# A change to a kernel

A Trainium2 kernel in raw Bass. Each change is traced through the code before it is run; then its result is given, and at the end why.

## The inputs

The reference program's inputs, by name, type and shape:

~~~text
x: float32 [32, 256, 256]
adj: float32 [256, 256]
L0_gnn_w3_w: float32 [256, 512]
L0_gnn_w3_b: float32 [256]
L0_gnn_u3_w: float32 [256, 256]
L0_gnn_u3_b: float32 [256]
L0_gnn_w4_w: float32 [256, 512]
L0_gnn_w4_b: float32 [256]
L0_gnn_w5_w: float32 [256, 512]
L0_gnn_w5_b: float32 [256]
L0_gnn_u5_w: float32 [256, 256]
L0_gnn_u5_b: float32 [256]
L1_gnn_Wq: float32 [256, 256]
L1_gnn_Wk: float32 [256, 256]
L1_gnn_Wv: float32 [256, 256]
L2_gnn_weight: float32 [256, 256]
L2_gnn_bias: float32 [256]
L3_gnn_weight: float32 [256, 256]
L3_gnn_bias: float32 [256]
~~~

## The kernel

This version passes the check below. Parts that the changes do not touch are left out, as marked.

~~~python
from contextlib import ExitStack
import concourse.bass as bass
from concourse import mybir
P = 128
F32 = mybir.dt.float32
F32R = mybir.dt.float32r
ALU = mybir.AluOpType
ACT = mybir.ActivationFunctionType
AX = mybir.AxisListType
EPS = 1e-5
TINY = 1.1754944e-38
class Split:
    def __init__(self, hi, lo):
        self.hi, self.lo = hi, lo
class State:
    def __init__(self, sb, sem, name, full, by_graph):
        self.feat = sb(f"{name}_feat", full)
        self.feat_hi, self.feat_lo = sb(f"{name}_feat_hi", full, F32R), sb(f"{name}_feat_lo", full, F32R)
        self.node_hi, self.node_lo = sb(f"{name}_node_hi", by_graph, F32R), sb(f"{name}_node_lo", by_graph, F32R)
        self.s_feat = sem(f"{name}_s_feat")
        self.s_feat_hi, self.s_feat_lo = sem(f"{name}_s_feat_hi"), sem(f"{name}_s_feat_lo")
        self.s_turned = sem(f"{name}_s_turned")
        self.s_node_hi, self.s_node_lo = sem(f"{name}_s_node_hi"), sem(f"{name}_s_node_lo")
class Lane:
    def __init__(self, sb, psum, sem, name, state, full):
        self.state = state
        self.ps0, self.ps1 = psum(f"{name}_ps0", full), psum(f"{name}_ps1", full)
        self.a_hi, self.a_lo = sb(f"{name}_a_hi", full, F32R), sb(f"{name}_a_lo", full, F32R)
        self.gate = sb(f"{name}_gate", full)
        self.rh_hi, self.rh_lo = sb(f"{name}_rh_hi", full, F32R), sb(f"{name}_rh_lo", full, F32R)
        self.z = sb(f"{name}_z", full)
        self.kept = sb(f"{name}_kept", full)
        self.cand = sb(f"{name}_cand", full)
        self.s_mixed = sem("{}_s_mixed".format(name))
        self.s_a_hi = sem("{}_s_a_hi".format(name))
        self.s_a_lo = sem("{}_s_a_lo".format(name))
        self.s_base = sem("{}_s_base".format(name))
        self.s_reset = sem("{}_s_reset".format(name))
        self.s_r = sem("{}_s_r".format(name))
        self.s_rh = sem("{}_s_rh".format(name))
        self.s_rh_hi = sem("{}_s_rh_hi".format(name))
        self.s_rh_lo = sem("{}_s_rh_lo".format(name))
        self.s_update = sem("{}_s_update".format(name))
        self.s_z = sem("{}_s_z".format(name))
        self.s_kept = sem("{}_s_kept".format(name))
        self.s_cand = sem("{}_s_cand".format(name))
# ... lines 47 to 58 stand in the diff
        self.y_hi, self.y_lo = per_graph(lane.rh_hi), per_graph(lane.rh_lo)
        self.v_hi, self.v_lo = v
        self.rel, self.rel_sq = per_graph(lane.gate), per_graph(lane.z)
        self.rel_hi, self.rel_lo = rel_split
        self.sq_sum = sq_sum
        G, N = sq_sum.shape[1:]
        C = N // P
        self.stats = sb(name + "_stats", [P, G, C, 6])
        self.moments = sb(name + "_moments", [P, G, C, 2])
# ... lines 68 to 86 stand in the diff
        self.s_v = sem(name + "_layer_v")
        self.s_v_hi = sem(name + "_layer_v_hi")
        self.s_v_lo = sem(name + "_layer_v_lo")
        self.s_rel = sem(name + "_layer_rel")
        self.s_masked = sem(name + "_layer_masked")
        self.s_rel_hi = sem(name + "_layer_rel_hi")
        self.s_rel_lo = sem(name + "_layer_rel_lo")
        self.s_rel_sq = sem(name + "_layer_rel_sq")
# ... lines 95 to 106 left out
def build(nc, x, adj, w3_w, w3_b, u3_w, u3_b, w4_w, w4_b, w5_w, w5_b, u5_w, u5_b, wq, wk, wv,
          l2_w, l2_b, l3_w, l3_b, out):
    B, N, D = x.shape
    C = N // P
    G = 2
    T = G * N
    PAIRS = B // G
    assert N == D and C == 2 and T == 512
    LAST = PAIRS - 1
    x_pairs = x.rearrange("(q g) (c p) d -> q p g c d", g=G, p=P)
    x_turnable = x.rearrange("b n d -> (b n) d").rearrange("(t r k) (c q i) -> t q k c r i", r=T // 32, k=32, q=4,
                                                            i=32)
    out_pairs = out.rearrange("(q g) (c p) d -> q p g c d", g=G, p=P)
    with ExitStack() as ctx:
        def sb(name, shape, dt=F32):
            return ctx.enter_context(nc.sbuf_tensor(name, shape, dt))
        def sem(name):
            return ctx.enter_context(nc.semaphore(name))
# ... lines 125 to 133 left out
        wvT = split_matrix("wvT")
        wqk = split_matrix("wqk")
        w2s = split_matrix("w2s")
        w3s = split_matrix("w3s")
        ident = sb("ident", [P, P])
        adj_nat = sb("adj_nat", [P, C, N])
# ... lines 140 to 146 left out
        bias_out = sb("bias_out", [P, 2, C, D])
        deg = sb("deg", [P, C])
        deg_floor = sb("deg_floor", [P, C])
# ... lines 150 to 155 stand in the diff
        state_b = State(sb, sem, "hb", [P, C, T], [P, G, C, D])
        front = Lane(sb, psum, sem, "f", state_f, [P, C, T])
        back = Lane(sb, psum, sem, "b", state_b, [P, C, T])
        def per_graph(t):
# ... lines 160 to 182 stand in the diff
        s_stored = sem("s_stored")
        s_load = {n: sem("s_load_" + n) for n in ("adj", "u3", "w4", "w3", "w5", "u5", "qk", "v", "l23", "bias", "bias_out")}
        s_consts, s_bias, s_halves = sem("s_consts"), sem("s_bias"), sem("s_halves")
# ... lines 186 to 191 stand in the diff
            return 8 * q + 2 * j + g + 1
        def conv(q, j, g=1):
            return 4 * q + 2 * j + g + 1
        prepared = [adjT, u3T, w4T, w34T, w5T, u5T, wvT, wqk, norm_adjT]
        def prep_bank(i):
            ps = (back.ps0, back.ps1)[i // 2 % 2]
            return ps[:, i % 2, :].rearrange("p (c n) -> p c n", c=C)
        def later(n):
            return not (isinstance(n, int) and n == 0)
        block = ctx.enter_context(nc.Block())
        @block.sync
        def _(sp):
            def rows(w):
                return w.rearrange("(c p) d -> p c d", p=P)
            sp.dma_start(adj_nat[:], rows(adj)).then_inc(s_load["adj"], 16)
# ... lines 207 to 210 left out
            sp.dma_start(w5_nat, rows(w5_w)).then_inc(s_load["w5"], 16)
            sp.dma_start(u5_nat, rows(u5_w)).then_inc(s_load["u5"], 16)
            sp.dma_start(wv_nat, rows(wv)).then_inc(s_load["v"], 16)
            sp.dma_start(wq_nat, rows(wq)).then_inc(s_load["qk"], 16)
            sp.dma_start(wk_nat, rows(wk)).then_inc(s_load["qk"], 16)
            sp.dma_start(w2_nat, rows(l2_w)).then_inc(s_load["l23"], 16)
            sp.dma_start(w3s_nat, rows(l3_w)).then_inc(s_load["l23"], 16)
            def load_front(p):
                if not later(p - 1):
                    sp.wait_ge(s_in_turned, upto(0))
                sp.wait_ge(state_f.s_node_lo, upto(2 * p - 2))
                sp.dma_start(x_front[:], x_pairs[p]).then_inc(s_x_front, 16)
            def load_blocks(p):
                if later(p - 1):
                    sp.wait_ge(state_f.s_feat, upto(2 * p - 2))
# ... lines 226 to 246 stand in the diff
        @block.gpsimd
        def _(pool):
            pool.memset(ident[:], 0.0).then_inc(s_consts, 1)
# ... lines 250 to 253 left out
            pool.affine_select(out=ident[:], in_=ident[:], compare_op=ALU.not_equal, fill=1.0, base=0,
                               pattern=[[-1, P]], channel_multiplier=1).then_inc(s_consts, 1)
            def inverse_std(Y, q, j, g):
                pool.wait_ge(Y.s_moments, ln(q, j, g))
# ... lines 258 to 263 stand in the diff
            def body(q):
# ... lines 265 to 305 left out
        def _(pe):
            def product(bank, stationary, moving, start=True, stop=True):
                terms = [(s, m) for (sh, sl), (mh, ml) in zip(stationary, moving)
                         for s, m in ((sh, mh), (sh, ml), (sl, mh))]
                for i, (s, m) in enumerate(terms):
                    last = pe.matmul(bank, s, m, start=start and i == 0, stop=stop and i == len(terms) - 1,
                                     skip_group_check=True)
                return last
            def columns(m, k):
                return [(m.hi[:, c, k * P:(k + 1) * P], m.lo[:, c, k * P:(k + 1) * P]) for c in range(C)]
            def whole(m):
                return [(m.hi[:, c, :], m.lo[:, c, :]) for c in range(C)]
            def graph_columns(hi, lo, g, k):
                return [(hi[:, g, c, k * P:(k + 1) * P], lo[:, g, c, k * P:(k + 1) * P]) for c in range(C)]
            def graph_whole(hi, lo, g):
                return [(hi[:, g, c, :], lo[:, g, c, :]) for c in range(C)]
            def turn_matrix(i, src):
                bank = prep_bank(i)
                for k in range(C):
                    for c in range(C):
                        last = pe.transpose(bank[:, k, c * P:(c + 1) * P], src[:, c, k * P:(k + 1) * P], ident[:])
                last.then_inc(s_prep, 1)
            def query_key_matrix():
                bank = prep_bank(7)
                for k in range(C):
                    for c in range(C):
                        last = pe.matmul(bank[:, k, :], wq_nat[:, c, k * P:(k + 1) * P], wk_nat[:, c, :],
                                         start=c == 0, stop=c == C - 1)
                last.then_inc(s_prep, 1)
            def turn_first(k):
                pe.wait_ge(s_x_front, 16)
                for g in range(G):
                    for c in range(C):
                        last = pe.transpose(front.ps0[:, k, g * N + c * P:g * N + (c + 1) * P],
                                            x_front[:, g, c, k * P:(k + 1) * P], ident[:])
                last.then_inc(s_in_turned, 1)
            def mix(L, n, k, pair=None):
                S = L.state
# ... lines 344 to 348 left out
                for g in range(G):
                    last = product(L.ps1[:, k, g * N:(g + 1) * N],
                                   graph_columns(S.node_hi, S.node_lo, g, k), whole(adjT))
                last.then_inc(L.s_mixed, 1)
            def base(L, n, k, pair=None):
                S = L.state
# ... lines 355 to 366 left out
            def update(L, n, k):
                pe.wait_ge(L.s_r, upto(n, k))
                product(L.ps0[:, k], columns(w34T, k), mixed(L), start=False).then_inc(L.s_update, 1)
            def candidate_mixed(L, n, k):
                pe.wait_ge(L.s_a_lo, upto(n))
                product(L.ps1[:, k], columns(w5T, k), mixed(L), stop=False)
            def candidate_reset(L, n, k):
                pe.wait_ge(L.s_rh_lo, upto(n))
                product(L.ps1[:, k], columns(u5T, k), [(L.rh_hi[:, c], L.rh_lo[:, c]) for c in range(C)],
                        start=False).then_inc(L.s_cand, 1)
            def turn(ps1, g, feat, done):
                for c in range(C):
                    for k in range(C):
                        last = pe.transpose(ps1[:, g, c * D + k * P:c * D + (k + 1) * P],
                                            feat[:, k, g * N + c * P:g * N + (c + 1) * P], ident[:])
                last.then_inc(done, 1)
# ... lines 383 to 412 stand in the diff
                pe.wait_ge(Y.s_v_lo, upto(q, g))
                pe.wait_ge(Y.s_sq_sum, upto(q, g))
                for c in range(C):
                    last = pe.matmul(Y.ps1[:, g, 2 * c:2 * c + 2], Y.sq_sum[:, g, c * P:(c + 1) * P], ones[:],
                                     start=True, stop=True, skip_group_check=True)
                last.then_inc(Y.s_norm, 1)
            def attend(Y, q, g):
                pe.wait_ge(Y.s_v_lo, upto(q, g))
                pe.wait_ge(Y.s_rel_lo, upto(q, g))
                for c in range(C):
                    last = product(Y.ps0[:, g, c * D:(c + 1) * D], graph_columns(Y.rel_hi, Y.rel_lo, g, c),
                                   graph_whole(Y.v_hi, Y.v_lo, g), start=c == 0)
                last.then_inc(Y.s_attended, 1)
            def mix_nodes(Y, q, j, g):
                pe.wait_ge(Y.s_x_lo, conv(q, j, g))
                if j == 0:
                    pe.wait_ge(Y.s_norm_sq, upto(q, g))
                for k in range(C):
                    last = product(Y.ps1[:, g, k * N:(k + 1) * N], graph_columns(Y.x_hi, Y.x_lo, g, k),
                                   whole((adjT, norm_adjT)[j]))
                last.then_inc(Y.s_ax, 1)
            def convolve(Y, q, j, g):
                pe.wait_ge(Y.s_filled, conv(q, j, g))
                pe.wait_ge(Y.s_ax_lo, conv(q, j, g))
                for c in range(C):
                    last = product(Y.ps0[:, g, c * D:(c + 1) * D], graph_columns(Y.y_hi, Y.y_lo, g, c),
                                   whole((w2s, w3s)[j]), start=False)
                last.then_inc(Y.s_conv, 1)
            def body(p, q):
# ... lines 442 to 455 left out
                candidate_reset(back, q, 1)
# ... lines 457 to 470 stand in the diff
                relate(main, q, 0)
# ... lines 472 to 503 left out
            def finish():
# ... lines 505 to 544 left out
                base(front, 2 * LAST + 2, 0)
# ... lines 546 to 573 stand in the diff
                relate(main, LAST - 1, 1)
                attend(main, LAST - 1, 0)
                keys(last_pair, 0, 1)
# ... lines 577 to 619 left out
            pe.wait_ge(s_load["u5"], 16)
            turn_matrix(5, u5_nat)
# ... lines 622 to 628 left out
                candidate_mixed(front, 0, k)
# ... lines 630 to 638 stand in the diff
            for k in range(C):
# ... lines 640 to 660 left out
        def _(act):
            def copy(dst, src):
                return act.activation(dst, src, ACT.Copy)
# ... lines 664 to 690 left out
            def update_gate(L, n, k):
                act.wait_ge(L.s_update, upto(n, k))
                act.activation(L.z[:, k], L.ps0[:, k], ACT.Sigmoid, bias=bias_z[:, k:k + 1]).then_inc(L.s_z, 1)
            def candidate(L, n, k):
                act.wait_ge(L.s_cand, upto(n, k))
                act.activation(L.cand[:, k], L.ps1[:, k], ACT.Tanh, bias=bias_c[:, k:k + 1]).then_inc(L.s_tanh, 1)
            def feat_hi(S, v, k):
                act.wait_ge(S.s_feat, upto(v, k))
                if S is state_b and later(v):
                    act.wait_ge(back.s_base, upto(v - 1))
                copy(S.feat_hi[:, k], S.feat[:, k]).then_inc(S.s_feat_hi, 1)
            def node_hi(S, v, g, turned):
                act.wait_ge(S.s_turned, turned)
                if S is state_b and later(v):
                    act.wait_ge(back.s_mixed, upto(v - 1))
                copy(S.node_hi[:, g].rearrange("p c d -> p (c d)"), front.ps1[:, g]).then_inc(S.s_node_hi, 1)
# ... lines 707 to 714 stand in the diff
                graph_hi(Y.v_hi, Y.ps1[:, g], Y.s_v, upto(q, g), g, Y.s_v_hi)
            def relation_hi(Y, q, g):
                act.wait_ge(Y.s_masked, upto(q, g))
# ... lines 718 to 724 stand in the diff
            def conv_ax_hi(Y, q, j, g):
                graph_hi(Y.y_hi, Y.ps1[:, g], Y.s_ax, conv(q, j, g), g, Y.s_ax_hi)
            def body(p, q):
# ... lines 728 to 743 left out
                reset_gate(front, 2 * p, 0)
# ... lines 745 to 753 stand in the diff
                feat_hi(state_f, 2 * p + 1, 0)
# ... lines 755 to 759 left out
                feat_hi(state_f, 2 * p + 1, 1)
# ... lines 761 to 787 left out
            def finish():
# ... lines 789 to 823 left out
                feat_hi(state_f, 2 * LAST + 2, 0)
                candidate(front, 2 * LAST + 1, 1)
                feat_hi(state_f, 2 * LAST + 2, 1)
# ... lines 827 to 831 left out
                    a_hi(front, 2 * LAST + 2, k)
# ... lines 833 to 854 stand in the diff
                relation_squares(main, LAST - 1, 1)
# ... lines 856 to 924 left out
        def _(dve):
            def full(t):
                return t.bitcast(F32)
            def prep_lo(i, src):
                dve.wait_ge(s_prep_hi, i + 1)
                m = (prepared + [w2s, w3s])[i]
                dve.tensor_tensor(m.lo[:], src, full(m.hi[:]), ALU.subtract).then_inc(s_prep_lo, 1)
            def sum_halves(w, name):
                dve.wait_ge(s_load[name], 16)
                dve.tensor_tensor(w[:, :, 0:D], w[:, :, 0:D], w[:, :, D:2 * D], ALU.add).then_inc(s_halves, 1)
            def update_minus_reset():
# ... lines 936 to 941 stand in the diff
            def reset_h(L, n, k):
                dve.wait_ge(L.state.s_feat, upto(n, k))
                dve.wait_ge(L.s_r, upto(n, k))
                dve.tensor_tensor(L.gate[:, k], L.gate[:, k], L.state.feat[:, k], ALU.mult).then_inc(L.s_rh, 1)
            def rh_lo(L, n, k):
                dve.wait_ge(L.s_rh_hi, upto(n, k))
                dve.tensor_tensor(L.rh_lo[:, k], L.gate[:, k], full(L.rh_hi[:, k]), ALU.subtract).then_inc(L.s_rh_lo, 1)
            def keep(L, n, k):
                dve.wait_ge(L.state.s_feat, upto(n, k))
                dve.wait_ge(L.s_z, upto(n, k))
                dve.scalar_tensor_tensor(L.kept[:, k], L.z[:, k], 1.0, L.state.feat[:, k], ALU.subtract,
                                         ALU.mult).then_inc(L.s_kept, 1)
            def candidate_part(L, n, k):
                dve.wait_ge(L.s_tanh, upto(n, k))
                dve.tensor_tensor(L.cand[:, k], L.z[:, k], L.cand[:, k], ALU.mult).then_inc(L.s_zc, 1)
            def new_h(L, n, k, dst, done):
# ... lines 958 to 963 stand in the diff
                new_h(front, 2 * p + 1, k, state_b.feat, state_b.s_feat)
            def feat_lo(S, v, k):
                dve.wait_ge(S.s_feat_hi, upto(v, k))
                dve.tensor_tensor(S.feat_lo[:, k], S.feat[:, k], full(S.feat_hi[:, k]),
                                  ALU.subtract).then_inc(S.s_feat_lo, 1)
            def node_lo(S, v, g):
                dve.wait_ge(S.s_node_hi, upto(v, g))
                dve.tensor_tensor(S.node_lo[:, g], front.ps1[:, g].rearrange("p (c d) -> p c d", c=C),
                                  full(S.node_hi[:, g]), ALU.subtract).then_inc(S.s_node_lo, 1)
            def input_nodes_lo(p, g):
                dve.wait_ge(state_f.s_node_hi, upto(2 * p, g))
                dve.tensor_tensor(state_f.node_lo[:, g], x_front[:, g], full(state_f.node_hi[:, g]),
                                  ALU.subtract).then_inc(state_f.s_node_lo, 1)
            def turn_blocks(p, k):
                dve.wait_ge(s_x_blocks, 64 * p)
                dve.transpose(state_f.feat[:, k], x_blocks[:, k]).then_inc(state_f.s_feat, 1)
# ... lines 980 to 989 stand in the diff
                    last = dve.bn_stats(Y.stats[:, g, c], layer_sum(Y, j, g, c))
                last.then_inc(Y.s_stats, 1)
            def moments_of(Y, q, j, g):
                dve.wait_ge(Y.s_stats, ln(q, j, g))
                dve.memset(Y.pad[:, g:g + 1], 0.0)
                for c in range(C):
                    last = dve.bn_aggr(Y.moments[:, g, c], Y.stats[:, g, c])
                last.then_inc(Y.s_moments, 1)
            def normalise(Y, q, j, g):
                dve.wait_ge(Y.s_rstd, ln(q, j, g))
                dst = Y.result if j == 3 else Y.normed
                if j == 3 and later(q):
                    dve.wait_ge(s_stored, 16 * q)
                for c in range(C):
                    last = dve.tensor_scalar(dst[:, g, c], layer_sum(Y, j, g, c), Y.moments[:, g, c, 0:1],
                                             Y.rstd[:, g, c:c + 1], ALU.subtract, ALU.mult)
# ... lines 1006 to 1020 stand in the diff
                dve.wait_ge(Y.s_normed, ln(q, j + 1, g))
                dve.tensor_tensor(graph_bank(Y.ps0, g), Y.normed[:, g], bias_out[:, j], ALU.add).then_inc(Y.s_filled, 1)
# ... lines 1023 to 1037 stand in the diff
                dve.wait_ge(Y.s_rel_sq, upto(q, g))
                dve.tensor_tensor(Y.sq_sum[:, g], Y.rel_sq[:, g, 0], Y.rel_sq[:, g, 1], ALU.add).then_inc(Y.s_sq_sum, 1)
            def norms(Y, q, g):
                dve.wait_ge(Y.s_norm, upto(q, g))
                dve.tensor_copy(Y.norm_sq[:, g], Y.ps1[:, g, 0:2 * C:2]).then_inc(Y.s_norm_sq, 1)
            def conv_x_lo(Y, q, j, g):
                graph_lo(Y.x_lo, Y.x_hi, Y.normed[:, g], Y.s_x_hi, conv(q, j, g), g, Y.s_x_lo)
            def conv_ax_lo(Y, q, j, g):
                graph_lo(Y.y_lo, Y.y_hi, graph_bank(Y.ps1, g), Y.s_ax_hi, conv(q, j, g), g, Y.s_ax_lo)
            def body(p, q):
# ... lines 1048 to 1052 left out
                    input_nodes_lo(p, k)
                reset_h(back, q, 0)
# ... lines 1055 to 1094 stand in the diff
                mask(main, q, 1)
# ... lines 1096 to 1101 left out
                feat_lo(state_f, 2 * p + 1, 1)
# ... lines 1103 to 1151 left out
            def finish():
# ... lines 1153 to 1164 left out
                a_lo(back, LAST - 1, 1)
                rh_lo(front, 2 * LAST, 1)
# ... lines 1167 to 1175 stand in the diff
                node_lo(state_f, 2 * LAST + 1, 1)
                for k in range(2):
                    reset_h(back, LAST - 1, k)
                for k in range(2):
# ... lines 1180 to 1185 stand in the diff
                    rh_lo(front, 2 * LAST + 1, k)
                rh_lo(back, LAST - 1, 1)
                keep(front, 2 * LAST + 1, 0)
                candidate_part(front, 2 * LAST + 1, 0)
                new_h(front, 2 * LAST + 1, 0, state_f.feat, state_f.s_feat)
# ... lines 1191 to 1193 left out
                new_h(front, 2 * LAST + 1, 1, state_f.feat, state_f.s_feat)
                for k in range(2):
                    feat_lo(state_f, 2 * LAST + 2, k)
# ... lines 1197 to 1210 stand in the diff
                reset_h(front, 2 * LAST + 2, 0)
                moments_of(main, LAST - 1, 0, 1)
# ... lines 1213 to 1237 stand in the diff
                keys_lo(main, LAST - 1, 1)
                keys_lo(last_pair, 0, 0)
                relation_lo(main, LAST - 1, 0)
# ... lines 1241 to 1247 stand in the diff
                relation_lo(last_pair, 0, 0)
                sum_attended(main, LAST - 1, 0)
# ... lines 1250 to 1333 left out
            dve.wait_ge(s_load["bias"], 16 * 5)
            dve.tensor_tensor(bias_z[:], bias_in[:, 0], bias_in[:, 1], ALU.add).then_inc(s_bias, 1)
            dve.tensor_tensor(bias_r[:], bias_in[:, 2], bias_in[:, 1], ALU.add).then_inc(s_bias, 1)
            dve.tensor_tensor(bias_c[:], bias_in[:, 3], bias_in[:, 4], ALU.add).then_inc(s_bias, 1)
# ... lines 1338 to 1345 left out
            for k in range(C):
                reset_h(front, 0, k)
            for k in range(C):
                rh_lo(front, 0, k)
            dve.tensor_reduce(deg[:], adj_nat[:], AX.X, ALU.add).then_inc(s_deg, 1)
            dve.wait_ge(s_deg, 1)
            dve.tensor_scalar(deg_floor[:], deg[:], TINY, None, ALU.max).then_inc(s_deg, 1)
            dve.tensor_scalar(deg_pos[:], deg[:], 0.0, None, ALU.is_gt).then_inc(s_deg, 1)
            dve.wait_ge(s_deg, 3)
            dve.wait_ge(s_deg_pow, 1)
            dve.tensor_tensor(deg_inv[:], deg_pow[:], deg_pos[:], ALU.mult).then_inc(s_deg, 1)
# ... lines 1357 to 1367 stand in the diff
            last.then_inc(s_rows, 1)
# ... lines 1369 to 1376 left out
            dve.wait_ge(s_prep, 9)
            for c in range(C):
                last = dve.tensor_scalar(norm_full[:, c], prep_bank(8)[:, c], deg_inv[:, c:c + 1], None, ALU.mult)
            last.then_inc(s_norm_full, 1)
# ... lines 1381 to 1413 left out
~~~

## The check

Each version is built for the chip and then run in the instruction-level simulator with its race detector on. The run must end, and the outputs must be finite and agree with the reference within bounds. A version can fail by a data race, a semaphore race, a deadlock, NaN or inf, wrong values, a read of memory that it has not written, or a refusal by the build. The simulator fills memory that was never written with NaN and refuses most reads of bytes that still belong to an earlier tile.

## Change 1, to the kernel above

~~~diff
--- before.py
+++ after.py
@@ -47,12 +47,14 @@
         self.s_tanh = sem("{}_s_tanh".format(name))
         self.s_zc = sem("{}_s_zc".format(name))
 class Layers:
-    def __init__(self, sb, sem, name, lane, per_graph, x, s_x, x_before, summed, normed, result, v, rel_split,
-                 sq_sum):
+    def __init__(self, sb, sem, name, lane, per_graph, input_t, s_input_t, pair_before, sum_split, normed, result, v,
+                 rel_split, sq_sum):
         self.ps0, self.ps1 = lane.ps0, lane.ps1
-        self.x, self.s_x, self.x_before = x, s_x, x_before
-        self.h3 = lane.cand
-        self.summed = summed
+        self.input_t, self.s_input_t, self.pair_before = input_t, s_input_t, pair_before
+        self.kept = lane.kept
+        self.zc, self.s_zc = lane.cand, lane.s_zc
+        self.sum_t = lane.cand
+        self.sum_hi, self.sum_lo = sum_split
         self.normed = normed
         self.result = result
         self.x_hi, self.x_lo = per_graph(lane.a_hi), per_graph(lane.a_lo)
@@ -68,19 +70,23 @@
         self.pad = sb(name + "_pad", [P, G])
         self.var_eps = sb(name + "_var_eps", [P, G, C])
         self.rstd = sb(name + "_rstd", [P, G, C])
+        self.inv_var = sb(name + "_inv_var", [P, G, C])
+        self.std = sb(name + "_std", [P, G, C])
         self.norm_sq = sb(name + "_norm_sq", [P, G, C])
         self.norm_inv = sb(name + "_norm_inv", [P, G, C])
-        self.s_h3 = sem(name + "_layer_h3")
-        self.s_h3_turned = sem(name + "_layer_h3_turned")
+        self.s_residual = sem(name + "_layer_residual")
+        self.s_sum_t = sem(name + "_layer_sum_t")
+        self.s_sum_hi = sem(name + "_layer_sum_hi")
+        self.s_sum_lo = sem(name + "_layer_sum_lo")
+        self.s_sum_turned = sem(name + "_layer_sum_turned")
+        self.s_inv_var = sem(name + "_layer_inv_var")
+        self.s_std = sem(name + "_layer_std")
         self.s_sum = sem(name + "_layer_sum")
         self.s_stats = sem(name + "_layer_stats")
         self.s_moments = sem(name + "_layer_moments")
         self.s_var = sem(name + "_layer_var")
         self.s_rstd = sem(name + "_layer_rstd")
         self.s_normed = sem(name + "_layer_normed")
-        self.s_x1_turned = sem(name + "_layer_x1_turned")
-        self.s_x1_hi = sem(name + "_layer_x1_hi")
-        self.s_x1_lo = sem(name + "_layer_x1_lo")
         self.s_y = sem(name + "_layer_y")
         self.s_y_hi = sem(name + "_layer_y_hi")
         self.s_y_lo = sem(name + "_layer_y_lo")
@@ -150,6 +156,8 @@
         deg_pos = sb("deg_pos", [P, C])
         deg_pow = sb("deg_pow", [P, C])
         deg_inv = sb("deg_inv", [P, C])
+        row_sum = sb("row_sum", [P, 3, C])
+        row_mean = sb("row_mean", [P, 3, C])
         def psum(name, shape):
             return ctx.enter_context(nc.psum_tensor(name, shape, F32))
         state_f = State(sb, sem, "hf", [P, C, T], [P, G, C, D])
@@ -160,23 +168,24 @@
             return t[:].rearrange("p c (k n) -> p c k n", k=C)
         w3s_in = sb("w3s_in", [P, C, D])
         x_front = sb("x_front", [P, G, C, D])
-        x_back = sb("x_back", [P, G, C, D])
         x_blocks = sb("x_blocks", [P, C, T])
-        s_x_front, s_x_back, s_x_blocks = sem("s_x_front"), sem("s_x_back"), sem("s_x_blocks")
+        input_t = sb("input_t", [P, C, T])
+        s_x_front, s_x_blocks, s_input_t = sem("s_x_front"), sem("s_x_blocks"), sem("s_input_t")
         def nodes(name, dt=F32):
             return sb(name, [P, G, C, D], dt)
-        main = Layers(sb, sem, "b", back, per_graph, x_back, s_x_back, 0,
-                      nodes("summed"), nodes("normed"), nodes("result"),
+        main = Layers(sb, sem, "b", back, per_graph, input_t, s_input_t, 0,
+                      (sb("sum_hi", [P, C, T], F32R), sb("sum_lo", [P, C, T], F32R)), nodes("normed"), nodes("result"),
                       (nodes("v_hi", F32R), nodes("v_lo", F32R)), (nodes("rel_hi", F32R), nodes("rel_lo", F32R)),
                       sb("sq_sum", [P, G, N]))
-        last_pair = Layers(sb, sem, "f", front, per_graph, x_front, s_x_front, LAST,
-                           per_graph(front.kept), per_graph(state_f.feat), per_graph(front.gate),
+        last_pair = Layers(sb, sem, "f", front, per_graph, x_front[:].rearrange("p g c d -> p g (c d)"), s_input_t, LAST,
+                           (state_b.feat_hi, state_b.feat_lo), per_graph(state_f.feat), per_graph(front.gate),
                            (per_graph(state_f.feat_hi), per_graph(state_f.feat_lo)), (state_f.node_hi, state_f.node_lo),
                            front.cand[:, 0, :].rearrange("p (g n) -> p g n", g=G))
         w3_nat, w4_nat, w5_nat = back.gate[:], back.z[:], back.kept[:]
         flat = lambda t: t[:].rearrange("p g c d -> p (g c) d")
-        u3_nat, u5_nat = flat(x_back)[:, 0:C], flat(x_back)[:, C:2 * C]
-        wq_nat, wk_nat = flat(main.summed)[:, 0:C], flat(main.summed)[:, C:2 * C]
+        halves = lambda t: (t[:, 0].rearrange("p (c d) -> p c d", c=C), t[:, 1].rearrange("p (c d) -> p c d", c=C))
+        u3_nat, u5_nat = halves(back.cand)
+        wq_nat, wk_nat = halves(state_b.feat)
         wv_nat, w2_nat = flat(main.normed)[:, 0:C], flat(main.normed)[:, C:2 * C]
         w3s_nat = w3s_in[:]
         adj_rows, norm_full = flat(main.result)[:, 0:C], flat(main.result)[:, C:2 * C]
@@ -186,6 +195,7 @@
         s_deg, s_deg_pow, s_rows, s_norm_full = sem("s_deg"), sem("s_deg_pow"), sem("s_rows"), sem("s_norm_full")
         s_prep, s_prep_hi, s_prep_lo = sem("s_prep"), sem("s_prep_hi"), sem("s_prep_lo")
         s_in_turned = sem("s_in_turned")
+        s_row_sum, s_row_mean, s_centred = sem("s_row_sum"), sem("s_row_mean"), sem("s_centred")
         def upto(n, k=1):
             return 2 * n + k + 1
         def ln(q, j, g):
@@ -226,21 +236,27 @@
                 for b in range(4):
                     sp.dma_start(x_blocks[32 * b:32 * b + 32].rearrange("k c (r i) -> k c r i", i=32),
                                  x_turnable[p, b]).then_inc(s_x_blocks, 16)
-            def load_back(q):
-                sp.wait_ge(main.s_sum, conv(q - 1, 0, 1))
-                sp.dma_start(x_back[:], x_pairs[q]).then_inc(s_x_back, 16)
+            def keep_input(p):
+                sp.wait_ge(state_f.s_feat, upto(2 * p))
+                if later(p):
+                    sp.wait_ge(main.s_residual, upto(p - 1))
+                sp.dma_start(input_t[:], state_f.feat[:]).then_inc(s_input_t, 16)
+            def keep_last_input():
+                sp.wait_ge(state_f.s_feat, upto(2 * LAST))
+                sp.wait_ge(state_f.s_node_lo, upto(2 * LAST))
+                sp.dma_start(last_pair.input_t, state_f.feat[:]).then_inc(s_input_t, 16)
             def store(Y, q):
                 sp.wait_ge(Y.s_normed, ln(q, 3, 1))
-                sp.dma_start(out_pairs[q + Y.x_before], Y.result[:]).then_inc(s_stored, 16)
+                sp.dma_start(out_pairs[q + Y.pair_before], Y.result[:]).then_inc(s_stored, 16)
             load_front(1)
             load_blocks(1)
-            sp.wait_ge(s_prep, 6)
-            sp.dma_start(x_back[:], x_pairs[0]).then_inc(s_x_back, 16)
+            keep_input(0)
             with sp.Fori(1, LAST) as p:
                 load_front(p + 1)
                 load_blocks(p + 1)
-                load_back(p)
+                keep_input(p)
                 store(main, p - 1)
+            keep_last_input()
             store(main, LAST - 1)
             store(last_pair, 0)
             sp.wait_ge(s_stored, 16 * PAIRS)
@@ -258,6 +274,10 @@
                 pool.tensor_tensor(Y.var_eps[:, g], Y.moments[:, g, :, 1], eps[:], ALU.add).then_inc(Y.s_var, 1)
                 pool.wait_ge(Y.s_var, ln(q, j, g))
                 pool.tensor_tensor(Y.rstd[:, g], Y.var_eps[:, g], neg_half[:], ALU.pow).then_inc(Y.s_rstd, 1)
+                if j == 0:
+                    pool.wait_ge(Y.s_rstd, ln(q, 0, g))
+                    pool.tensor_tensor(Y.inv_var[:, g], Y.rstd[:, g], Y.rstd[:, g], ALU.mult).then_inc(Y.s_inv_var, 1)
+                    pool.tensor_tensor(Y.std[:, g], Y.var_eps[:, g], Y.rstd[:, g], ALU.mult).then_inc(Y.s_std, 1)
             def inverse_norm(Y, q, g):
                 pool.wait_ge(Y.s_norm_sq, upto(q, g))
                 pool.tensor_tensor(Y.norm_inv[:, g], Y.norm_sq[:, g], neg_half[:], ALU.pow).then_inc(Y.s_norm_inv, 1)
@@ -383,30 +403,29 @@
             def turn_h(S, v, g):
                 pe.wait_ge(S.s_feat, upto(v))
                 turn(front.ps1, g, S.feat, S.s_turned)
-            def turn_h3(Y, q, g):
-                pe.wait_ge(Y.s_h3, upto(q))
-                turn(Y.ps1, g, Y.h3, Y.s_h3_turned)
-            def turn_x1(Y, q, g):
-                pe.wait_ge(Y.s_normed, ln(q, 0, g))
+            def turn_sum(Y, q, g):
+                pe.wait_ge(Y.s_sum_t, upto(q))
+                turn(Y.ps1, g, Y.sum_t, Y.s_sum_turned)
+            def sum_whole(Y, g):
+                return [(Y.sum_hi[:, c, g * N:(g + 1) * N], Y.sum_lo[:, c, g * N:(g + 1) * N]) for c in range(C)]
+            def sum_columns(Y, g, k):
+                at = g * N + k * P
+                return [(Y.sum_hi[:, c, at:at + P], Y.sum_lo[:, c, at:at + P]) for c in range(C)]
+            def keys(Y, q, g):
+                pe.wait_ge(Y.s_sum_lo, upto(q))
                 for k in range(C):
-                    for c in range(C):
-                        last = pe.transpose(Y.ps1[:, g, k * N + c * P:k * N + (c + 1) * P],
-                                            Y.normed[:, g, c, k * P:(k + 1) * P], ident[:])
-                last.then_inc(Y.s_x1_turned, 1)
-            def keys(Y, q, g):
-                pe.wait_ge(Y.s_x1_lo, upto(q, g))
-                for k in range(C):
-                    last = product(Y.ps0[:, g, k * N:(k + 1) * N], columns(wqk, k), graph_whole(Y.x_hi, Y.x_lo, g))
+                    last = product(Y.ps0[:, g, k * N:(k + 1) * N], columns(wqk, k), sum_whole(Y, g))
                 last.then_inc(Y.s_y, 1)
             def values(Y, q, g):
-                pe.wait_ge(Y.s_x1_lo, upto(q, g))
+                pe.wait_ge(Y.s_sum_lo, upto(q))
+                pe.wait_ge(Y.s_normed, ln(q, 0, g))
                 for c in range(C):
-                    last = product(Y.ps1[:, g, c * D:(c + 1) * D], graph_columns(Y.x_hi, Y.x_lo, g, c), whole(wvT))
+                    last = product(Y.ps1[:, g, c * D:(c + 1) * D], sum_columns(Y, g, c), whole(wvT))
                 last.then_inc(Y.s_v, 1)
             def relate(Y, q, g):
                 pe.wait_ge(Y.s_y_lo, upto(q, g))
                 for c in range(C):
-                    last = product(Y.ps0[:, g, c * N:(c + 1) * N], graph_columns(Y.x_hi, Y.x_lo, g, c),
+                    last = product(Y.ps0[:, g, c * N:(c + 1) * N], sum_columns(Y, g, c),
                                    graph_whole(Y.y_hi, Y.y_lo, g))
                 last.then_inc(Y.s_rel, 1)
             def sum_squares(Y, q, g):
@@ -457,14 +476,12 @@
                 reset(front, 2 * p, 0)
                 base(front, 2 * p, 1, p)
                 for k in range(2):
-                    turn_h3(main, q, k)
+                    turn_sum(main, q, k)
                 update(front, 2 * p, 0)
                 reset(front, 2 * p, 1)
                 candidate_mixed(front, 2 * p, 0)
                 update(front, 2 * p, 1)
-                turn_x1(main, q, 0)
                 candidate_mixed(front, 2 * p, 1)
-                turn_x1(main, q, 1)
                 keys(main, q, 0)
                 candidate_reset(front, 2 * p, 0)
                 keys(main, q, 1)
@@ -546,28 +563,24 @@
                 for k in range(2):
                     mix(front, 2 * LAST + 2, k)
                 for k in range(2):
-                    turn_h3(main, LAST - 1, k)
+                    turn_sum(main, LAST - 1, k)
                 base(front, 2 * LAST + 2, 1)
                 for k in range(2):
                     reset(front, 2 * LAST + 2, k)
                 candidate_mixed(front, 2 * LAST + 2, 1)
                 update(front, 2 * LAST + 2, 0)
-                turn_x1(main, LAST - 1, 0)
                 candidate_mixed(front, 2 * LAST + 2, 0)
                 update(front, 2 * LAST + 2, 1)
-                turn_x1(main, LAST - 1, 1)
                 for k in range(2):
                     candidate_reset(front, 2 * LAST + 2, k)
                 keys(main, LAST - 1, 0)
                 values(main, LAST - 1, 0)
-                turn_h3(last_pair, 0, 0)
+                turn_sum(last_pair, 0, 0)
                 relate(main, LAST - 1, 0)
-                turn_h3(last_pair, 0, 1)
+                turn_sum(last_pair, 0, 1)
                 values(main, LAST - 1, 1)
-                turn_x1(last_pair, 0, 0)
                 keys(main, LAST - 1, 1)
                 keys(last_pair, 0, 0)
-                turn_x1(last_pair, 0, 1)
                 values(last_pair, 0, 0)
                 relate(last_pair, 0, 0)
                 sum_squares(main, LAST - 1, 0)
@@ -630,9 +643,8 @@
             pe.wait_ge(s_prep_lo, 6)
             for k in range(C):
                 candidate_reset(front, 0, k)
-            pe.wait_ge(s_load["v"], 16)
+            pe.wait_ge(s_centred, 3)
             turn_matrix(6, wv_nat)
-            pe.wait_ge(s_load["qk"], 32)
             query_key_matrix()
             for g in range(G):
                 turn_h(state_f, 1, g)
@@ -707,8 +719,9 @@
             def graph_hi(dst, src, ready, count, g, done):
                 act.wait_ge(ready, count)
                 copy(dst[:, g].rearrange("p c n -> p (c n)"), src).then_inc(done, 1)
-            def x1_hi(Y, q, g):
-                graph_hi(Y.x_hi, Y.ps1[:, g], Y.s_x1_turned, upto(q, g), g, Y.s_x1_hi)
+            def sum_hi(Y, q, k):
+                act.wait_ge(Y.s_sum_t, upto(q, k))
+                copy(Y.sum_hi[:, k], Y.sum_t[:, k]).then_inc(Y.s_sum_hi, 1)
             def keys_hi(Y, q, g):
                 graph_hi(Y.y_hi, Y.ps0[:, g], Y.s_y, upto(q, g), g, Y.s_y_hi)
             def values_hi(Y, q, g):
@@ -718,7 +731,10 @@
                 copy(Y.rel_hi[:, g], Y.rel[:, g]).then_inc(Y.s_rel_hi, 1)
             def relation_squares(Y, q, g):
                 act.wait_ge(Y.s_masked, upto(q, g))
-                act.activation(Y.rel_sq[:, g], Y.rel[:, g], ACT.Square).then_inc(Y.s_rel_sq, 1)
+                act.wait_ge(Y.s_std, upto(q, g))
+                for c in range(C):
+                    last = act.activation(Y.rel_sq[:, g, c], Y.rel[:, g, c], ACT.Square, scale=Y.std[:, g, c:c + 1])
+                last.then_inc(Y.s_rel_sq, 1)
             def conv_x_hi(Y, q, j, g):
                 act.wait_ge(Y.s_normed, ln(q, j + 1, g))
                 copy(Y.x_hi[:, g], Y.normed[:, g]).then_inc(Y.s_x_hi, 1)
@@ -745,9 +761,9 @@
                 rh_hi(front, 2 * p, 0)
                 update_gate(front, 2 * p, 0)
                 reset_gate(front, 2 * p, 1)
-                x1_hi(main, q, 0)
+                sum_hi(main, q, 0)
                 rh_hi(front, 2 * p, 1)
-                x1_hi(main, q, 1)
+                sum_hi(main, q, 1)
                 update_gate(front, 2 * p, 1)
                 keys_hi(main, q, 0)
                 candidate(front, 2 * p, 0)
@@ -833,22 +849,22 @@
                 reset_gate(front, 2 * LAST + 2, 0)
                 rh_hi(front, 2 * LAST + 2, 0)
                 reset_gate(front, 2 * LAST + 2, 1)
-                x1_hi(main, LAST - 1, 0)
+                sum_hi(main, LAST - 1, 0)
                 update_gate(front, 2 * LAST + 2, 0)
                 rh_hi(front, 2 * LAST + 2, 1)
                 update_gate(front, 2 * LAST + 2, 1)
-                x1_hi(main, LAST - 1, 1)
+                sum_hi(main, LAST - 1, 1)
                 for k in range(2):
                     candidate(front, 2 * LAST + 2, k)
                 keys_hi(main, LAST - 1, 0)
                 values_hi(main, LAST - 1, 0)
                 relation_hi(main, LAST - 1, 0)
-                x1_hi(last_pair, 0, 0)
+                sum_hi(last_pair, 0, 0)
                 relation_squares(main, LAST - 1, 0)
                 values_hi(main, LAST - 1, 1)
                 keys_hi(main, LAST - 1, 1)
                 keys_hi(last_pair, 0, 0)
-                x1_hi(last_pair, 0, 1)
+                sum_hi(last_pair, 0, 1)
                 values_hi(last_pair, 0, 0)
                 relation_squares(last_pair, 0, 0)
                 relation_hi(last_pair, 0, 0)
@@ -936,6 +952,19 @@
                 dve.wait_ge(s_halves, 2)
                 dve.tensor_tensor(w3_nat[:, :, 0:D], w3_nat[:, :, 0:D], w4_nat[:, :, 0:D],
                                   ALU.subtract).then_inc(s_halves, 1)
+            def centre():
+                dve.wait_ge(s_load["v"], 16)
+                dve.wait_ge(s_load["qk"], 32)
+                three = (wq_nat, wk_nat, wv_nat)
+                for i, w in enumerate(three):
+                    dve.tensor_reduce(row_sum[:, i], w, AX.X, ALU.add).then_inc(s_row_sum, 1)
+                dve.wait_ge(s_row_sum, 3)
+                dve.tensor_scalar(row_mean[:], row_sum[:], 1.0 / D, None, ALU.mult).then_inc(s_row_mean, 1)
+                dve.wait_ge(s_row_mean, 1)
+                for i, w in enumerate(three):
+                    for c in range(C):
+                        last = dve.tensor_scalar(w[:, c], w[:, c], row_mean[:, i, c:c + 1], None, ALU.subtract)
+                    last.then_inc(s_centred, 1)
             def a_lo(L, n, k):
                 dve.wait_ge(L.s_a_hi, upto(n, k))
                 dve.tensor_tensor(L.a_lo[:, k], L.ps1[:, k], full(L.a_hi[:, k]), ALU.subtract).then_inc(L.s_a_lo, 1)
@@ -958,6 +987,17 @@
                 dve.wait_ge(L.s_kept, upto(n, k))
                 dve.wait_ge(L.s_zc, upto(n, k))
                 dve.tensor_tensor(dst[:, k], L.cand[:, k], L.kept[:, k], ALU.subtract).then_inc(done, 1)
+            def first_h(p, k):
+                dve.wait_ge(s_input_t, 16 * p + 16)
+                new_h(front, 2 * p, k, state_f.feat, state_f.s_feat)
+            def residual(Y, L, q, n, k):
+                dve.wait_ge(L.s_kept, upto(n, k))
+                dve.wait_ge(Y.s_input_t, 16 * (q + Y.pair_before) + 16)
+                dve.tensor_tensor(Y.kept[:, k], Y.kept[:, k], Y.input_t[:, k], ALU.subtract).then_inc(Y.s_residual, 1)
+            def new_sum(Y, q, n, k):
+                dve.wait_ge(Y.s_residual, upto(q, k))
+                dve.wait_ge(Y.s_zc, upto(n, k))
+                dve.tensor_tensor(Y.sum_t[:, k], Y.zc[:, k], Y.kept[:, k], ALU.subtract).then_inc(Y.s_sum_t, 1)
             def hand_over_h(p, k):
                 if later(p):
                     dve.wait_ge(back.s_kept, upto(p - 1, k))
@@ -980,10 +1020,14 @@
             def input_lo(p, k):
                 feat_lo(state_f, 2 * p, k)
             def layer_sum(Y, j, g, c):
-                return Y.summed[:, g, c] if j < 2 else Y.ps0[:, g, c * D:(c + 1) * D]
+                if j == 1:
+                    return Y.normed[:, g, c]
+                return (Y.ps1 if j == 0 else Y.ps0)[:, g, c * D:(c + 1) * D]
             def stats_of(Y, q, j, g):
-                if j < 2:
-                    dve.wait_ge(Y.s_sum, 4 * q + 2 * j + g + 1)
+                if j == 0:
+                    dve.wait_ge(Y.s_sum_turned, upto(q, g))
+                elif j == 1:
+                    dve.wait_ge(Y.s_sum, upto(q, g))
                 else:
                     dve.wait_ge(Y.s_conv, conv(q, j - 2, g))
                 for c in range(C):
@@ -1006,15 +1050,11 @@
                 last.then_inc(Y.s_normed, 1)
             def graph_bank(ps, g):
                 return ps[:, g].rearrange("p (c d) -> p c d", c=C)
-            def sum_gnn(Y, q, g):
-                dve.wait_ge(Y.s_x, 16 * (q + Y.x_before) + 16)
-                dve.wait_ge(Y.s_h3_turned, upto(q, g))
-                dve.tensor_tensor(Y.summed[:, g], graph_bank(Y.ps1, g), Y.x[:, g], ALU.add).then_inc(Y.s_sum, 1)
             def sum_attended(Y, q, g):
                 dve.wait_ge(Y.s_norm_inv, upto(q, g))
                 dve.wait_ge(Y.s_attended, upto(q, g))
                 for c in range(C):
-                    last = dve.scalar_tensor_tensor(Y.summed[:, g, c], Y.ps0[:, g, c * D:(c + 1) * D],
+                    last = dve.scalar_tensor_tensor(Y.normed[:, g, c], Y.ps0[:, g, c * D:(c + 1) * D],
                                                     Y.norm_inv[:, g, c:c + 1], Y.normed[:, g, c], ALU.mult, ALU.add)
                 last.then_inc(Y.s_sum, 1)
             def fill(Y, q, j, g):
@@ -1023,15 +1063,20 @@
             def graph_lo(lo, hi, src, ready, count, g, done):
                 dve.wait_ge(ready, count)
                 dve.tensor_tensor(lo[:, g], src, full(hi[:, g]), ALU.subtract).then_inc(done, 1)
-            def x1_lo(Y, q, g):
-                graph_lo(Y.x_lo, Y.x_hi, graph_bank(Y.ps1, g), Y.s_x1_hi, upto(q, g), g, Y.s_x1_lo)
+            def sum_lo(Y, q, k):
+                dve.wait_ge(Y.s_sum_hi, upto(q, k))
+                dve.tensor_tensor(Y.sum_lo[:, k], Y.sum_t[:, k], full(Y.sum_hi[:, k]), ALU.subtract).then_inc(Y.s_sum_lo, 1)
             def keys_lo(Y, q, g):
                 graph_lo(Y.y_lo, Y.y_hi, graph_bank(Y.ps0, g), Y.s_y_hi, upto(q, g), g, Y.s_y_lo)
             def values_lo(Y, q, g):
                 graph_lo(Y.v_lo, Y.v_hi, graph_bank(Y.ps1, g), Y.s_v_hi, upto(q, g), g, Y.s_v_lo)
             def mask(Y, q, g):
                 dve.wait_ge(Y.s_rel, upto(q, g))
-                dve.tensor_tensor(Y.rel[:, g], graph_bank(Y.ps0, g), adj_nat[:], ALU.mult).then_inc(Y.s_masked, 1)
+                dve.wait_ge(Y.s_inv_var, upto(q, g))
+                for c in range(C):
+                    last = dve.scalar_tensor_tensor(Y.rel[:, g, c], Y.ps0[:, g, c * N:(c + 1) * N],
+                                                    Y.inv_var[:, g, c:c + 1], adj_nat[:, c], ALU.mult, ALU.mult)
+                last.then_inc(Y.s_masked, 1)
             def relation_lo(Y, q, g):
                 graph_lo(Y.rel_lo, Y.rel_hi, Y.rel[:, g], Y.s_rel_hi, upto(q, g), g, Y.s_rel_lo)
             def squares_sum(Y, q, g):
@@ -1055,40 +1100,40 @@
                 a_lo(front, 2 * p, 0)
                 rh_lo(back, q, 0)
                 keep(back, q, 0)
+                residual(main, back, q, q, 0)
                 input_lo(p, 0)
                 reset_h(back, q, 1)
                 input_lo(p, 1)
                 rh_lo(back, q, 1)
                 candidate_part(back, q, 0)
                 a_lo(front, 2 * p, 1)
-                new_h(back, q, 0, main.h3, main.s_h3)
+                new_sum(main, q, q, 0)
                 keep(back, q, 1)
+                residual(main, back, q, q, 1)
                 candidate_part(back, q, 1)
-                new_h(back, q, 1, main.h3, main.s_h3)
+                new_sum(main, q, q, 1)
                 reset_h(front, 2 * p, 0)
-                sum_gnn(main, q, 0)
                 stats_of(main, q, 0, 0)
                 moments_of(main, q, 0, 0)
-                sum_gnn(main, q, 1)
                 stats_of(main, q, 0, 1)
                 rh_lo(front, 2 * p, 0)
                 moments_of(main, q, 0, 1)
                 reset_h(front, 2 * p, 1)
                 for k in range(2):
                     normalise(main, q, 0, k)
-                x1_lo(main, q, 0)
+                sum_lo(main, q, 0)
                 rh_lo(front, 2 * p, 1)
-                x1_lo(main, q, 1)
+                sum_lo(main, q, 1)
                 for k in range(2):
                     keep(front, 2 * p, k)
                 keys_lo(main, q, 0)
                 candidate_part(front, 2 * p, 0)
-                new_h(front, 2 * p, 0, state_f.feat, state_f.s_feat)
+                first_h(p, 0)
                 mask(main, q, 0)
                 feat_lo(state_f, 2 * p + 1, 0)
                 keys_lo(main, q, 1)
                 candidate_part(front, 2 * p, 1)
-                new_h(front, 2 * p, 1, state_f.feat, state_f.s_feat)
+                first_h(p, 1)
                 squares_sum(main, q, 0)
                 values_lo(main, q, 0)
                 relation_lo(main, q, 0)
@@ -1167,9 +1212,9 @@
                 for k in range(2):
                     keep(front, 2 * LAST, k)
                 candidate_part(front, 2 * LAST, 0)
-                new_h(front, 2 * LAST, 0, state_f.feat, state_f.s_feat)
+                first_h(LAST, 0)
                 candidate_part(front, 2 * LAST, 1)
-                new_h(front, 2 * LAST, 1, state_f.feat, state_f.s_feat)
+                first_h(LAST, 1)
                 feat_lo(state_f, 2 * LAST + 1, 0)
                 node_lo(state_f, 2 * LAST + 1, 0)
                 feat_lo(state_f, 2 * LAST + 1, 1)
@@ -1180,6 +1225,7 @@
                     a_lo(front, 2 * LAST + 1, k)
                 reset_h(front, 2 * LAST + 1, 0)
                 keep(back, LAST - 1, 0)
+                residual(main, back, LAST - 1, LAST - 1, 0)
                 rh_lo(back, LAST - 1, 0)
                 reset_h(front, 2 * LAST + 1, 1)
                 for k in range(2):
@@ -1197,14 +1243,13 @@
                 for k in range(2):
                     node_lo(state_f, 2 * LAST + 2, k)
                 keep(back, LAST - 1, 1)
+                residual(main, back, LAST - 1, LAST - 1, 1)
                 candidate_part(back, LAST - 1, 1)
                 for k in range(2):
-                    new_h(back, LAST - 1, k, main.h3, main.s_h3)
+                    new_sum(main, LAST - 1, LAST - 1, k)
                 a_lo(front, 2 * LAST + 2, 0)
-                sum_gnn(main, LAST - 1, 0)
                 a_lo(front, 2 * LAST + 2, 1)
                 stats_of(main, LAST - 1, 0, 0)
-                sum_gnn(main, LAST - 1, 1)
                 moments_of(main, LAST - 1, 0, 0)
                 normalise(main, LAST - 1, 0, 0)
                 stats_of(main, LAST - 1, 0, 1)
@@ -1213,25 +1258,25 @@
                 reset_h(front, 2 * LAST + 2, 1)
                 normalise(main, LAST - 1, 0, 1)
                 rh_lo(front, 2 * LAST + 2, 0)
-                x1_lo(main, LAST - 1, 0)
+                sum_lo(main, LAST - 1, 0)
                 rh_lo(front, 2 * LAST + 2, 1)
                 keep(front, 2 * LAST + 2, 0)
-                x1_lo(main, LAST - 1, 1)
+                residual(last_pair, front, 0, 2 * LAST + 2, 0)
+                sum_lo(main, LAST - 1, 1)
                 keep(front, 2 * LAST + 2, 1)
+                residual(last_pair, front, 0, 2 * LAST + 2, 1)
                 candidate_part(front, 2 * LAST + 2, 0)
-                new_h(front, 2 * LAST + 2, 0, last_pair.h3, last_pair.s_h3)
+                new_sum(last_pair, 0, 2 * LAST + 2, 0)
                 candidate_part(front, 2 * LAST + 2, 1)
-                new_h(front, 2 * LAST + 2, 1, last_pair.h3, last_pair.s_h3)
+                new_sum(last_pair, 0, 2 * LAST + 2, 1)
                 keys_lo(main, LAST - 1, 0)
-                sum_gnn(last_pair, 0, 0)
                 stats_of(last_pair, 0, 0, 0)
                 moments_of(last_pair, 0, 0, 0)
                 mask(main, LAST - 1, 0)
-                sum_gnn(last_pair, 0, 1)
                 normalise(last_pair, 0, 0, 0)
                 stats_of(last_pair, 0, 0, 1)
                 moments_of(last_pair, 0, 0, 1)
-                x1_lo(last_pair, 0, 0)
+                sum_lo(last_pair, 0, 0)
                 values_lo(main, LAST - 1, 0)
                 normalise(last_pair, 0, 0, 1)
                 values_lo(main, LAST - 1, 1)
@@ -1241,7 +1286,7 @@
                 squares_sum(main, LAST - 1, 0)
                 values_lo(last_pair, 0, 0)
                 mask(last_pair, 0, 0)
-                x1_lo(last_pair, 0, 1)
+                sum_lo(last_pair, 0, 1)
                 norms(main, LAST - 1, 0)
                 squares_sum(last_pair, 0, 0)
                 mask(main, LAST - 1, 1)
@@ -1357,11 +1402,12 @@
             for k in range(C):
                 keep(front, 0, k)
                 candidate_part(front, 0, k)
-                new_h(front, 0, k, state_f.feat, state_f.s_feat)
+                first_h(0, k)
             for k in range(C):
                 feat_lo(state_f, 1, k)
             for g in range(G):
                 node_lo(state_f, 1, g)
+            centre()
             dve.wait_ge(s_deg, 4)
             for c in range(C):
                 last = dve.tensor_scalar(adj_rows[:, c], adj_nat[:, c], deg_inv[:, c:c + 1], None, ALU.mult)
~~~

### Trace

1. Hunks, in order.
- Layers: takes `input_t`, `s_input_t`, `pair_before` and `sum_split`. `sum_t`, `zc` alias `lane.cand` and `kept` aliases `lane.kept`. Adds `inv_var`, `std` and new semaphores, and drops the x1 and h3 ones.
- Buffers: adds `row_sum`, `row_mean` and `input_t`; drops `x_back` and `summed`. `last_pair.input_t` is `x_front`, and its sum split is `state_b.feat_hi/lo`. u3/u5 staging moves to `back.cand`, wq/wk staging to `state_b.feat`.
- SP: `keep_input` and `keep_last_input` replace `load_back`.
- Pool: `inv_var` and `std` at j == 0.
- PE: `turn_sum` replaces `turn_h3`; `turn_x1` goes; keys, values and relate read `sum_hi/lo`; preparation waits on `s_centred`.
- ACT: `sum_hi` replaces `x1_hi`; squares take a per-partition scale.
- DVE: `centre`, `first_h`, `residual`, `new_sum`, `sum_lo`; layer 0 reads `ps1`; `mask` multiplies by `inv_var`; body, finish and prologue calls change.

2. Counters. `upto(n, k=1)` is 2n+k+1. So `upto(0)` is 2, `upto(0,0)` is 1, and `upto(q)` demands both halves of version q.

3. Can `keep_input` copy a stale or overwritten `state_f.feat`? It waits for `state_f.s_feat` at `upto(2 * p)`: 2 at p=0, 6 at p=1. `first_h(p,k)`, the next overwrite, waits for `s_input_t` 16p+16. At p=0 that is 16, from the first copy; at LAST it is 16·LAST+16, from `keep_last_input`. Each copy needs a feat version that comes after the previous `first_h`, so two copies never share the semaphore in flight. That agrees with the Trainium skill's DMA page, by which only the full 16 shows that all data landed.

4. Can `input_t` be refilled while `residual` reads it? For p=1, `keep_input` waits for `main.s_residual` at `upto(0)` = 2. In body(1,0), both `residual(main, back, q, q, k)` calls stand before `first_h(p, 0)`, so the wait is reachable and closes the overwrite. The final copy goes to `x_front`. It waits for `state_f.s_node_lo` at `upto(2 * LAST)`, which follows `input_nodes_lo` and, through `s_node_hi`, the ACT read. Shapes are [P,2,512] on both sides.

5. Are the centred weights written before use? `centre` waits for the v and qk loads, orders sum, mean and subtraction by semaphores, and increments `s_centred` three times. PE waits for 3 before `turn_matrix(6, wv_nat)` and `query_key_matrix()`. The latter reads `state_b.feat`. The first `new_h` into that buffer depends on front candidates for version 1, and those depend on `turn_h(state_f, 1, g)`, issued on PE after the query-key product. The remaining prologue lines are left out, but nothing printed contradicts this.

6. Does `values` overwrite `ps1` while DVE still takes layer-0 sums from it? `values` now has `pe.wait_ge(Y.s_normed, ln(q, 0, g))`, and `normalise` is the last reader of that bank. That line settles it.

7. Loop body order for main, q=0. ACT runs `sum_hi(main, q, 0)`, `sum_hi(main, q, 1)`, then `keys_hi(main, q, 0)`. DVE runs both `sum_lo` before `keys_lo(main, q, 0)`. PE `keys` waits for `s_sum_lo` = `upto(0)` = 2, and both increments precede anything that needs keys. At a middle q=3 the target is 8, reached by the same two calls. In finish, main LAST-1 again has `sum_lo(main, LAST - 1, 0)` and `(…, 1)` before `keys_lo(main, LAST - 1, 0)`, with both `sum_hi` ahead of `keys_hi` on ACT. The main path moves.

8. Does the same hold for last_pair, whose halves are spread apart? Previously `keys` waited for one graph, `s_x1_lo` at `upto(q, g)`, so graph 1's split could come late. The new line is `pe.wait_ge(Y.s_sum_lo, upto(q))`, and halves are now feature chunks that both graphs need. For `keys(last_pair, 0, 0)` the target is 2, on last_pair's own semaphore.

The increments are `sum_lo(last_pair, 0, 0)`, giving 1, and `sum_lo(last_pair, 0, 1)`, giving 2.

DVE order in finish is: `sum_lo(last_pair, 0, 0)`, `values_lo(main, LAST - 1, 0)`, `normalise(last_pair, 0, 0, 1)`, `values_lo(main, LAST - 1, 1)`, `keys_lo(main, LAST - 1, 1)`, `keys_lo(last_pair, 0, 0)`, …, `mask(last_pair, 0, 0)`, and only then `sum_lo(last_pair, 0, 1)`.

`keys_lo(last_pair, 0, 0)` waits for `s_y_hi` at 1. That comes from ACT `keys_hi(last_pair, 0, 0)`, which waits for `s_y` at 1, from PE `keys(last_pair, 0, 0)`, which waits for `s_sum_lo` at 2. The second increment is behind the waiting DVE instruction. That is a cycle DVE → ACT → PE → DVE.

9. Could something else supply the count? The only increment of this semaphore is in `sum_lo`, and the pair runs once, so no earlier trip leaves surplus. The left-out lines after line 1250 follow the blocked `keys_lo` on the same queue, so they cannot help.

ACT closes a second cycle by itself: `keys_hi(main, LAST - 1, 1)`, `keys_hi(last_pair, 0, 0)`, then `sum_hi(last_pair, 0, 1)`. The first half's split is available, the second's is not, and `keys_hi` for last_pair blocks the ACT queue in front of it. The Trainium skill's PSUM page calls the ScalarE and VectorE queues strict FIFO, so neither late half can pass the wait.

10. Remaining places. `squares_sum(last_pair, 0, 0)` writes into `front.cand[:, 0]`, the bytes of `sum_t[:, 0]`; its readers `sum_hi(last_pair, 0, 0)`, `sum_lo(last_pair, 0, 0)` and the PE turn precede it. The `mask` form has one PSUM input (`ps0`), one SBUF tensor and an SBUF pointer scalar, which is legal. `std` reaches ACT through `s_std` at `upto(q, g)`, incremented in g order by Pool. The pow and multiply on Pool read SBUF only, with a wait on `s_rstd` between them.

11. Weighing. The steady-state loop shows no printed fault, and no earlier race was found. The tail stop is certain on every schedule: `keys(last_pair, 0, 0)` needs both halves, while DVE and ACT each queue the second half behind an instruction needing those keys. The run is forecast to go through all the pairs of the loop and then hang in finish, before the last pair is stored.

Verdict before the run: it deadlocks (chance of passing: 2 in 100).

### Result

The version deadlocked.

~~~text
DeadlockException: Deadlock detected!
simulate(): machine quiescent with 66 timeline(s) still parked — deadlock:
  core 0 I-163: parked on SemWait { wait: SyncWait { sync_type: semaphore, id: 154, ant_name: Some("b_layer_moments"), wait_mode: sem_ge_imm, wait_value: Some(1), wait_reg: None }, receive_overhead_ns: 35 }
  core 0 I-2748: parked on SemWait { wait: SyncWait { sync_type: semaphore, id: 103, ant_name: Some("hf_s_turned"), wait_mode: sem_ge_imm, wait_value: Some(1), wait_reg: None }, receive_overhead_ns: 8 }
[cut]
~~~

## Trying a fix

`hf_s_turned` at 1 is the first count that PE's prologue `turn_h(state_f, 1, 0)` gives, so the parked waiter is likely `node_hi` of version 1 on ACT. The run therefore stops in the prologue, before the tail; Pool's wait for `b_layer_moments` at 1 only follows from it. Change 1 put `pe.wait_ge(s_centred, 3)` in front of that `turn_h`, and put `centre()`, the only source of the count, behind `node_lo(state_f, 1, g)` on DVE. `node_lo` needs `node_hi`, which needs `turn_h`: a cycle that step 5 missed. A repair must run `centre()` before DVE needs version 1's splits; it needs only the loads, and the PE wait has to stay. The same slip stands in the tail, as step 8 found: both second halves move up next to the first.

~~~diff
--- before.py
+++ after.py
@@ -861,9 +861,9 @@
                 relation_hi(main, LAST - 1, 0)
                 sum_hi(last_pair, 0, 0)
+                sum_hi(last_pair, 0, 1)
                 relation_squares(main, LAST - 1, 0)
                 values_hi(main, LAST - 1, 1)
                 keys_hi(main, LAST - 1, 1)
                 keys_hi(last_pair, 0, 0)
-                sum_hi(last_pair, 0, 1)
                 values_hi(last_pair, 0, 0)
                 relation_squares(last_pair, 0, 0)
@@ -1278,4 +1278,5 @@
                 moments_of(last_pair, 0, 0, 1)
                 sum_lo(last_pair, 0, 0)
+                sum_lo(last_pair, 0, 1)
                 values_lo(main, LAST - 1, 0)
                 normalise(last_pair, 0, 0, 1)
@@ -1287,5 +1288,4 @@
                 values_lo(last_pair, 0, 0)
                 mask(last_pair, 0, 0)
-                sum_lo(last_pair, 0, 1)
                 norms(main, LAST - 1, 0)
                 squares_sum(last_pair, 0, 0)
@@ -1404,9 +1404,9 @@
                 candidate_part(front, 0, k)
                 first_h(0, k)
+            centre()
             for k in range(C):
                 feat_lo(state_f, 1, k)
             for g in range(G):
                 node_lo(state_f, 1, g)
-            centre()
             dve.wait_ge(s_deg, 4)
             for c in range(C):
~~~

`centre()` then waits only for loads and its own sums, so PE gets its 3 and reaches `turn_h`. In the tail both `new_sum(last_pair, ...)` calls precede the moved splits, and ACT's wait before them, for `mask(main, LAST - 1, 0)`, is served earlier on DVE. No count or buffer changes. The remaining risk is a race or wrong value in the loop or the left-out tail, which the early stop hid; it looks smaller than the chance of a pass. Chance of passing: 80 in 100.

The patched version passed the check.

The pass confirms the order that the patch sets: the run got through the prologue, the loop and the tail (not run on a chip). The patch cures the fault. Both waits keep their counts, and the work that gives those counts now stands, on its own queues, in front of the work that needs the waiting engine. The centred weights stay; `feat_lo(state_f, 1, k)` now queues behind `centre()`. The tail hunks had no run of their own, so that cycle rests on the code. ACT's prologue calls are left out, so its `node_hi` of version 1 is inferred from the count that `node_lo` waits for and from the parked wait. The try's "must" is too strict: by the printed lines, issuing both `turn_h(state_f, 1, g)` on PE ahead of its wait for `s_centred` would also open the prologue cycle (not run).

## Why change 1 failed

The rule comes from the code, with the strict FIFO that the Trainium skill's PSUM page gives the ScalarE and VectorE queues: a wait holds all behind it on its queue. Before the change PE waited on the loads `s_load["v"]` and `s_load["qk"]`, which depend on no DVE work, so the place of DVE's work did not matter there. The same cycle would hang a chip (not run).

The trace in hindsight. The outcome was reached by a wrong first cause: steps 8 and 9 placed the stop in `finish`, while the message shows it in the prologue.

Step 5 is false in "nothing printed contradicts this": the printed `centre()` stands after `node_lo(state_f, 1, g)`, and PE's `turn_h` after the `s_centred` wait. So `centre()` was never reached, and the centred weights were never written.

Step 9 is false in letting all left-out lines after line 1250 follow the blocked `keys_lo`: lines 1338 to 1345, for one, belong to the prologue, which runs first. Its finding on the count does not need that sentence.

Step 11 is false in "go through all the pairs of the loop": not even main's first moments came. Its "certain on every schedule" is false too, since the prologue cycle stops every schedule before the tail.

The tail cycle of steps 8 and 9 holds in the code (2 needed, 1 given), but the failing run never reached it, and the patched version lacks it.

To carry over. When a wait is turned to another engine's work, or asks for more of it, list what stands before that work on its queue and check that none of it needs, even through a third engine, what the waiting engine issues after the wait.
